# A change to a kernel

A Trainium2 kernel in raw Bass. Each change is traced through the code before it is run; then its result is given, and at the end why.

## The inputs

From the reference program:

~~~python
kernel_name = 'mk_flamingo_gated_d2_seqx_r8_c0b0f7'
~~~

The reference program's inputs, by name, type and shape:

~~~text
x: float32 [64, 64, 256]
ctx_512: float32 [64, 64, 64]
g_xattn: float32 [2]
g_ffn: float32 [2]
L0_ffn_gate_w: float32 [64, 256]
L0_ffn_gu_w: float32 [64, 128, 256]
L0_ffn_dp_w: float32 [64, 256, 64]
L0_ffn_sh_gate_w: float32 [64, 256]
L0_ffn_sh_up_w: float32 [64, 256]
L0_ffn_sh_down_w: float32 [256, 64]
L0_ffn_sh_gate1_w: float32 [1, 256]
L1_xattn_Wc: float32 [256, 256]
L1_xattn_bc: float32 [256]
L1_ffn_w_fc: float32 [1024, 256]
L1_ffn_w_proj: float32 [256, 1024]
~~~

## The kernel

This version passes the check below. Parts that the changes do not touch are left out, as marked.

~~~python
import numpy as np
import concourse.bass as bass
from concourse import mybir
ALU = mybir.AluOpType
ACT = mybir.ActivationFunctionType
AX = mybir.AxisListType
F32 = mybir.dt.float32
F16 = mybir.dt.float16
BF16 = mybir.dt.bfloat16
I32 = mybir.dt.int32
RMAX = bass.bass_isa.ReduceOp.max
P = 128
# ... lines 13 to 18 left out
CH = 512
# ... lines 20 to 31 left out
HALF = (14, 18)
HT = HALF[0]
HX = max(HALF)
FROM = (0, HT, NT)
GT = 4
TILES = tuple(-(-(8 * n + E - 1) // GT) * GT for n in HALF)
TMAX = max(TILES)
NG = TILES[0] // GT
NGG = sum(TILES) // GT
# ... lines 41 to 68 left out
def attention_table():
# ... lines 70 to 76 left out
    for layer, (nk, d) in enumerate(LAYERS):
        put(f"ones{layer}", np.arange(nk)[None, :] % 2 == (r >= S))
        rp = 2 * P // nk
        put(f"part{layer}", (r % 64 // rp == np.arange(64 // rp)[None, :]) * (r % rp < 2 * d))
    return t
def route_columns():
    at, out = 0, {}
    for name, width in (("tri", P), ("ones", P), ("ident", P), ("eid", E), ("base", E), ("upto", E), ("below", E), ("part", E)):
# ... lines 85 to 87 left out
def route_table():
# ... lines 89 to 101 left out
    put("part", (r == np.arange(E)[None, :]) / P)
# ... lines 103 to 135 left out
def sweep(eng, step, last, lead=4):
# ... lines 137 to 141 left out
    for t in range(NT - 4, last + 1):
# ... lines 143 to 156 left out
def flamingo_block(nc, x_in, ctx, ctxT, gates, consts, wpairs, wsmall, wshdown, wc_in, bc_in, wfc_in, wproj_in, out):
# ... lines 158 to 264 left out
    W8X = ver[:, 0:8 * (HALF[1] - 16), :].rearrange("p (t k) a -> p t (k a)", k=8)
# ... lines 266 to 324 left out
    d_x, d_kd, d_ctx = ([sem(f"{n}{part}") for part in range(parts)] for n, parts in (("d_x", 3), ("d_kd", 2), ("d_ctx", 3)))
# ... lines 326 to 377 left out
    with nc.Block() as block:
# ... lines 379 to 385 left out
        ADDS = 8
# ... lines 387 to 395 left out
        def _(sp):
# ... lines 397 to 407 left out
            def keys(g, layer, first=0, last=None):
# ... lines 409 to 411 left out
                for k in range(first, last or nk):
# ... lines 413 to 415 left out
            def values(part, halves=(0, 1)):
                b0, b1 = PARTS[part]
                for half in halves:
                    sp.dma_start(V[half * S:(half + 1) * S, b0:b1, :], ctx[b0:b1].rearrange("b t c -> t b c")).then_inc(d_ctx[part], 16)
# ... lines 420 to 500 left out
            sp.wait_ge(M["cb"], ADDS * HT)
# ... lines 502 to 519 left out
        def _(pool):
            pool.memset(neghalf[:, :], -0.5).then_inc(half_set, 1)
            pool.memset(epsilon[:, :], EPS).then_inc(half_set, 1)
            pool.memset(ZERO, 0.0).then_inc(half_set, 1)
            pool.wait_ge(half_set, 3)
            def rstd(t, j, layer):
                n, l = STAT_BASE[layer] + t + 1, LNS[layer]
                pool.wait_ge(l["mv"], n)
                pool.tensor_tensor(ve[:, j, :], mv[:, j, 1:2], epsilon[:, :], ALU.add).then_inc(l["ve"], 1)
                pool.wait_ge(l["ve"], n)
                pool.tensor_tensor(rs[:, j, :], ve[:, j, :], neghalf[:, :], ALU.pow).then_inc(l["rs"], 1)
            def deviations(t, j):
                n = t + 5
                if inside(t + 4):
                    pool.wait_ge(LNA["mv"], STAT_BASE[2] + t + 5)
                if inside(t - 3):
                    pool.wait_ge(LND["mv"], t - 2)
                a, z = (j if inside(t + 4) else 3 - j), (3 - j if inside(t - 3) else j)
                at = slice(min(a, z), max(a, z) + 1, abs(z - a) or 1)
                k = 1 + (a != z)
                pool.tensor_tensor(ve[:, at, :], mv[:, at, 1:2], epsilon[:, :].unsqueeze(1).to_broadcast([P, k, 1]), ALU.add).then_inc(ve2, 1)
                pool.wait_ge(ve2, n)
                pool.tensor_tensor(rs[:, at, :], ve[:, at, :], neghalf[:, :].unsqueeze(1).to_broadcast([P, k, 1]), ALU.pow).then_inc(rs2, 1)
            def attention(layer, a):
                nk, d, npair, w, nmx, _ = attention_shape(layer)
                hk = nk // 2
                ones = cv(f"ones{layer}")
                if layer == 0:
                    pool.wait_ge(d_small, 16 * 3)
                else:
                    pool.wait_ge(M["gu"], NGG * GT)
                for j in range(2):
                    pool.memset(VD[j].rearrange("p b w -> p (b w)"), 0.0).then_inc(a["vd_set"], 1)
                for q in range(NXG):
                    pool.memset(XG[q].rearrange("p g w -> p (g w)"), 0.0).then_inc(a["vd_set"], 1)
                pool.wait_ge(a["vd_set"], 2)
                for j in range(2):
                    for b in range(2):
                        pool.tensor_copy(VD[j][:, b, :].rearrange("p (k w) -> p k w", k=nk)[:, :, d], ones).then_inc(a["vd_set"], 1)
                def step(t, q):
                    j = q % 2
                    if layer == 0 and inside(t - 1):
                        pool.wait_ge(whi_done, 2 * t)
                        stand_alone(pool, side_v)
                        pool.tensor_tensor(gu_view(t - 1, SW), stage[1 - j][0].rearrange("p m e i -> p e m i"), gu_view(t - 1, 0), ALU.subtract).then_inc(wlo_done, 1)
                    if layer == 0 and inside(t + 3):
                        rstd(t + 3, 1 - j, 0)
                    if layer == 1 and (inside(t + 4) or inside(t - 3)):
                        deviations(t, j)
                    if layer == 0 and inside(t + 1):
                        if known(t) and t in (-1, 3, 11):
                            pool.wait_ge(d_ctx[(-1, 3, 11).index(t)], 32)
                        if past(t, 1):
                            pool.wait_ge(a["pv_ready"], t)
                            stand_alone(pool, side_v)
                        pool.tensor_tensor(VD[1 - j].rearrange("p b (n h w) -> p (b n) h w", h=2, w=P // nk)[:, :, :, 0:d],
                                           V[:, bass.ds((t + 1) * 2, 2), :].rearrange("p b (n h d) -> p (b n) h d", h=2, d=d),
                                           ones[:, 0:2].unsqueeze(1).unsqueeze(3).to_broadcast([P, 2 * npair, 2, d]), ALU.mult).then_inc(a["vd_ready"], 1)
                    if layer == 0 and inside(t - 1):
                        pool.wait_ge(wlo_done, 2 * t - 1)
                        stand_alone(pool, side_v)
                        pool.wait_ge(a["vd_ready"], min(t + 2, NT) if known(t) else t + 2)
                        stand_alone(pool, side_v)
                        pool.tensor_tensor(RW[I:P, bass.ds(2 * t - 2, 2), KT * P:SW], stage[1 - j][1][I:P],
                                           RW[I:P, bass.ds(2 * t - 2, 2), KT * P:SW], ALU.subtract).then_inc(wlo_done, 1)
                        pool.wait_ge(wlo_done, 2 * t)
                        stand_alone(pool, side_v)
                if layer == 0:
                    sweep(pool, step, LAST[layer], 12)
                else:
                    for t in range(-3, LAST[layer] + 1):
                        if t == -3:
                            deviations(t - 1, 0)
                        if t >= 1:
                            for n in range(asked(t), min(asked(t) + 2, asked(t + 1))):
                                gather(8 * HT + n)
                        step(t, t % NKD)
                        if t == -3:
                            for i in range(2):
                                pool.wait_ge(d_ys[i], 16 * len(range(i, NGG, 2)))
# ... lines 600 to 606 stand in the diff
                    pool.wait_ge(got[n % NGOT], got_count(n % NGOT, n))
                if k == 0 and t >= NSLOT:
                    pool.wait_ge(M["cb"], ADDS * (t - NSLOT + 1))
                pool.indirect_dma_start(SLOTS[half_of(t)][t % NSLOT][:, k * H:(k + 1) * H], None, ys[half_of(t)],
                                        bass.IndirectOffsetOnAxis(ap=idx[:, t, k:k + 1], axis=0)).then_inc(got[n % NGOT], 16)
            attention(0, A[0])
            pool.wait_ge(A[0]["x_done"], NT)
            def batch_deviations(t):
                n, l = STAT_BASE[1] + t + LNB, LNS[1]
                pool.wait_ge(l["mv"], n)
                pool.tensor_tensor(ver[:, t:t + LNB, :], mvr[:, t:t + LNB, 1:2], epsilon[:, :].unsqueeze(1).to_broadcast([P, LNB, 1]), ALU.add).then_inc(l["ve"], LNB)
                pool.wait_ge(l["ve"], n)
                pool.tensor_tensor(rsr[:, t:t + LNB, :], ver[:, t:t + LNB, :], neghalf[:, :].unsqueeze(1).to_broadcast([P, LNB, 1]), ALU.pow).then_inc(l["rs"], LNB)
            batch_deviations(0)
            for t in range(NT):
                if t in (1, 3, 5):
                    batch_deviations((t + 1) // 2 * LNB)
                pool.wait_ge(R_["lo"], t + 1)
                pool.wait_ge(R_["place"], place_at("index", t))
                for n in range(t * 8, t * 8 + 8):
                    if n >= NSENT:
                        pool.wait_ge(sent[n % NSENT], 16 * (n // NSENT))
                    pool.indirect_dma_start(xs[half_of(t)], bass.IndirectOffsetOnAxis(ap=at_row[:, t, n % 8:n % 8 + 1], axis=0), ROW[t % NROW], None).then_inc(sent[n % NSENT], 16)
            for i in range(NSENT):
                pool.wait_ge(sent[i], sent_count(i, NT))
            pool.wait_ge(M["wt"], 1)
            pool.memset(KDS[:, :, :].rearrange("p b t -> p (b t)"), 0.0).then_inc(kd_zero, 1)
            pool.wait_ge(M["ix"], IX_DONE)
            for i in range(2):
                pool.wait_ge(d_ys[i], 16 * len(range(i, NG, 2)))
            for n in range(8 * HT):
                gather(n)
            attention(1, A[1])
            def rounded_x(c):
                cc, uu = CX[c % NCX], UX[c % NCX]
                pool.wait_ge(F["sx_ready"], c)
                pool.wait_ge(F["c_done"], c + 1)
                pool.tensor_tensor(uu, uu, cc, ALU.add).then_inc(F["u_done"], 1)
                pool.wait_ge(F["u_done"], c + 1)
                pool.tensor_tensor(X8[:, :, c * CH:(c + 1) * CH], uu.rearrange("p (k t) -> p k t", k=KT),
                                   cc.rearrange("p (k t) -> p k t", k=KT), ALU.subtract).then_inc(F["x8_ready"], 1)
            for c in range(1, NCH):
                rounded_x(c)
        @block.scalar
        def _(act):
            def weight_magnitudes(n):
                act.wait_ge(F["was"], 3)
                if n >= 2:
                    act.wait_ge(F["w8_ready"], n - 1)
                src = (WF, WP)[n // 2][:, (n % 2) * 2 * CH:(n % 2 + 1) * 2 * CH]
                act.activation(CW8[n % 2], src, ACT.Abs, scale=FS[:, 18 + n // 2:19 + n // 2]).then_inc(F["wabs"], 1)
            act.wait_ge(d_small, 16 * 3)
            act.activation(tg[:, :], gate[:, :], ACT.Tanh).then_inc(tanh_done, 1)
            def attention(layer, a):
                nk, d, npair, w, nmx, nsc = attention_shape(layer)
                act.wait_ge(a["vd_set"], 6 + NXG)
                def exps(t, j, n):
                    if past(t, 2):
                        act.wait_ge(a["pv_ready"], t - 1)
                    act.wait_ge(a["sc_ready"], t * npair + n + 1)
                    act.activation(EX[4 * j + n], bank[4 + n], ACT.Exp, scale=d ** -0.5).then_inc(a["ex_ready"], 1)
                def step(t, q):
                    j = q % 2
                    if layer == 1 and known(t) and t == 0:
                        for i in range(2):
                            act.wait_ge(d_ys[i], 16 * len(range(i, NGG, 2)))
                    if inside(t):
                        for n in range(npair // 2):
                            exps(t, j, n)
                    if inside(t + 2):
                        act.wait_ge(a["t1_ready"], t + 3)
                        act.copy(Q1[j], bank[0].rearrange("p (g s) -> p g s", g=G)).then_inc(a["q_ready"], 1)
                    if inside(t):
                        for n in range(npair // 2, npair):
                            exps(t, j, n)
                    if inside(t - 1):
                        act.wait_ge(a["pv_ready"], t)
                        act.copy(PVS.rearrange("p g (b s) -> p g b s", b=2),
                                 bank[1].rearrange("p (b g s) -> p g b s", b=2, g=G)).then_inc(a["pvs_ready"], 1)
                    if inside(t + 1):
# ... lines 687 to 819 left out
        def _(dve):
# ... lines 821 to 863 left out
            def weight_rounding(n):
                part = slice((n % 2) * 2 * CH, (n % 2 + 1) * 2 * CH)
                src = (WF, WP)[n // 2][:, part]
                dst = (WF8, WP8)[n // 2].rearrange("p k f -> p (k f)")[:, part]
# ... lines 868 to 870 left out
            def attention(layer, a):
# ... lines 872 to 901 left out
                def short_keys(t, q):
# ... lines 903 to 906 left out
                    for n in range(nk // 4):
                        mm = dve.tensor_scalar(K16[q % 2][:, :, n * 2 * S:(n + 1) * 2 * S], KD[q], cv(f"part{layer}")[:, n:n + 1], None, ALU.mult)
# ... lines 909 to 943 left out
                def second_step(t, q):
# ... lines 945 to 977 left out
                    if inside(t + 4):
                        if t + 4 >= HT:
                            dve.wait_ge(M["cb"], ADDS * (t + 5))
# ... lines 981 to 1123 left out
            def own_places(h):
                own = P1[:, FROM[h]:FROM[h + 1], :]
                dve.scalar_tensor_tensor(own, OFF[:, h:h + 1, :].to_broadcast([P, HALF[h], E]), float(P), own, ALU.mult, ALU.add).then_inc(M["ix"], 1)
# ... lines 1127 to 1153 left out
                dve.wait_ge(M["key"], 7 * n + 7)
                for i in range(2):
                    mm = dve.max(K8B[:, t + i, :], KB[:, i, :])
                mm.then_inc(M["key8"], 1)
            flat = lambda v: v.rearrange("p t k -> p (t k)")
            def bias_rows():
                dve.memset(BROW[32:64], 0.0).then_inc(M["wt8"], 1)
                dve.memset(BROW[64:BK], 0.0).then_inc(M["wt8"], 1)
                dve.memset(one16, 1.0).then_inc(M["wt8"], 1)
                dve.wait_ge(d_late, 16 * 2)
                dve.tensor_copy(bias_part, bc).then_inc(M["wt8"], 1)
                dve.wait_ge(M["wt8"], BIAS_FROM + 4)
                dve.tensor_copy(BROW[32:33], bias_part).then_inc(M["wt8"], 1)
                dve.tensor_tensor(bc, bc, bias_part, ALU.subtract).then_inc(M["wt8"], 1)
                dve.wait_ge(M["wt8"], BIAS_FROM + 6)
                dve.tensor_copy(bias_part, bc).then_inc(M["wt8"], 1)
                dve.wait_ge(M["wt8"], BIAS_FROM + 7)
                dve.tensor_copy(BROW[64:65], bias_part).then_inc(M["wt8"], 1)
                dve.tensor_tensor(bc, bc, bias_part, ALU.subtract).then_inc(M["wt8"], 1)
                dve.wait_ge(M["wt8"], BIAS_FROM + 9)
                dve.tensor_copy(BROW[96:97], bc).then_inc(M["wt8"], 1)
                dve.wait_ge(M["wt8"], BIAS_FROM + 10)
                dve.memset(BROW[0:32], 0.0).then_inc(M["wt8"], 1)
            def shares(n):
                step = 2 ** 23 + 2 ** 22
                if n == 0:
                    dve.wait_ge(M["key8"], NT // 2)
                    dve.tensor_scalar(flat(W8), flat(K8A), float(step), None, ALU.add).then_inc(M["wt8"], 1)
                    dve.wait_ge(M["wt8"], 1)
                    dve.tensor_scalar(flat(W8), flat(W8), float(step), None, ALU.subtract).then_inc(M["wt8"], 1)
                if n == 1:
                    dve.wait_ge(M["wt8"], 2)
                    for i, key in enumerate((K8A, K8B)):
                        dve.scalar_tensor_tensor(flat(key), flat(key), 0.25, flat(W8), ALU.subtract, ALU.subtract).then_inc(M["wt8"], 1)
                if n == 2:
                    dve.wait_ge(M["wt8"], 4)
                    dve.scalar_tensor_tensor(flat(K8A), flat(K8B), 2.0 ** -17, flat(K8A), ALU.mult, ALU.add).then_inc(M["wt8"], 1)
                    dve.wait_ge(M["wt8"], 5)
                    dve.tensor_reduce(SUW, K8A, AX.X, ALU.add).then_inc(M["wt8"], 1)
                if n == 3:
                    dve.wait_ge(M["wt8"], 6)
                    dve.reciprocal(SUW, SUW).then_inc(M["wt8"], 1)
                    dve.wait_ge(M["wt8"], 7)
                    dve.tensor_scalar(SUW, SUW, tg[:, 2:3], None, ALU.mult).then_inc(M["wt8"], 1)
                    dve.wait_ge(M["wt8"], 8)
                    dve.tensor_tensor(W8, K8A, SUW.unsqueeze(2).to_broadcast([P, NT, 8]), ALU.mult).then_inc(M["wt"], 1)
            def beside(g):
                if g == NG + 9:
                    bias_rows()
                if g < NHALF:
                    own_places(g)
                elif g < NHALF + 8:
                    for t in range(4 * (g - NHALF), 4 * (g - NHALF) + 4):
                        own_first8(t)
                elif g == NHALF + 8:
                    own_index()
                elif NHALF + 9 <= g < NHALF + 9 + NT:
                    n = g - NHALF - 9
                    (keys_of, keys_first8)[n % 2](n // 2)
                elif NHALF + 9 + NT <= g < NHALF + 11 + NT:
                    for n in range(2):
                        shares(2 * (g - NHALF - 9 - NT) + n)
                elif g == NHALF + 11 + NT:
                    dve.wait_ge(M["wt"], 1)
                    dve.tensor_copy(W8L, W8[:, HT:HT + 16, :]).then_inc(M["w8"], 1)
                    dve.tensor_copy(W8X, W8[:, HT + 16:NT, :]).then_inc(M["w8"], 1)
            def combine(m):
                t, n = m // ADDS, m % ADDS
                w = (W8[:, t, :] if t < HT else W8L[:, t - HT, :] if t < HT + 16 else W8X[:, t - HT - 16, :])
                rows = SLOTS[half_of(t)][t % NSLOT].rearrange("p (k h) -> p k h", k=8)
                if n == 0:
                    got_all(dve, t)
                    if t == HT:
                        dve.wait_ge(M["w8"], 2)
                else:
                    dve.wait_ge(M["cb"], m)
                dve.scalar_tensor_tensor(tile_x(t), rows[:, n, :], w[:, n:n + 1], tile_x(t), ALU.mult, ALU.add).then_inc(M["cb"], 1)
            def sums_beside(g, part):
                first, last = (min(max((4 * (g - NG - 8) + part + z) * HT * ADDS // (4 * (NGG - NG - 8)), 0), HT * ADDS) for z in range(2))
                for m in range(first, last):
# ... lines 1234 to 1240 stand in the diff
                dve.wait_ge(R_["tp"], NT + 2 * g + 2)
                if g >= 2:
                    dve.wait_ge(M["gu"], (g - 1) * GT)
                dve.tensor_copy(XTP[g % 2][:, 2:4], tpm[1]).then_inc(M["xd"], 1)
            turned_rows(0)
            for j in range(2):
                dve.memset(IL[j][I:P].rearrange("p q t -> p (q t)"), 0.0).then_inc(il_zero, 1)
            for g in range(NGG + 1):
                j = g % 2
                if g + 1 < NGG:
                    turned_rows(g + 1)
                sums_beside(g, 0)
                if g < NGG:
                    dve.wait_ge(M["gu"], (g + 1) * GT)
                    dve.wait_ge(M["sl"], g + 1)
                    if g >= 2:
                        dve.wait_ge(M["ih"], g - 1)
                        dve.wait_ge(M["il"], g - 1)
                    dve.tensor_tensor(IN[j], gub[j][I:P, :], SL[j], ALU.mult).then_inc(M["in"], 1)
                sums_beside(g, 1)
                if g >= 1:
                    i = g - 1
                    dve.wait_ge(M["dn"], i + 1)
                    if i >= 2:
                        dve.wait_ge(d_ys[i % 2], 16 * (i // 2))
                    dve.tensor_copy(YS[i % 2][:, 0:2, :], yb[i % 2][0]).then_inc(M["ye"], 1)
                sums_beside(g, 2)
                if g < NGG:
                    dve.wait_ge(M["ih"], g + 1)
                    if g >= 2:
                        dve.wait_ge(M["dn"], g - 1)
                    dve.tensor_copy(IH[j][I:P], IH[j][0:I]).then_inc(M["ih2"], 1)
                    dve.tensor_tensor(IL[j][0:I], IN[j].rearrange("p (q t) -> p q t", q=GT), IH[j][0:I], ALU.subtract).then_inc(M["il"], 1)
                beside(g)
                sums_beside(g, 3)
            attention(1, A[1])
            dve.wait_ge(F["am_done"], NT)
            biggest(FS[:, 0:1], AM[:, :], F["am_done"])
            spread(1, 2)
            dve.wait_ge(F["amx"], 2)
            dve.tensor_scalar(FS[:, 8:9], BACK[1][:, 0:1], 1.0 / FP8_MAX, 1e-6, ALU.mult, ALU.max).then_inc(F["ams"], 1)
            dve.wait_ge(F["ams"], 1)
            dve.reciprocal(FS[:, 11:12], FS[:, 8:9]).then_inc(F["ams"], 1)
            dve.wait_ge(F["ams"], 2)
            dve.tensor_scalar(FS[:, 17:18], FS[:, 11:12], GRID, None, ALU.mult).then_inc(F["ams"], 1)
            dve.tensor_tensor(FS[:, 16:17], FS[:, 8:9], FS[:, 9:10], ALU.mult).then_inc(F["ams"], 1)
            dve.wait_ge(F["ams"], 4)
            def round_x(c):
                cc, uu = CX[c % NCX], UX[c % NCX]
                halves = lambda ap: ap.rearrange("p (k t) -> p k t", k=KT)
                if c == 0:
                    quantise(XF[:, :, 0:CH], FS[:, 11:12], halves(cc), halves(uu), c, "")
                    dve.wait_ge(F["u_done"], 1)
                    dve.tensor_tensor(X8[:, :, 0:CH], halves(uu), halves(cc), ALU.subtract).then_inc(F["x8_ready"], 1)
                else:
                    dve.wait_ge(F["abs_ready"], c + 1)
                    dve.tensor_scalar(cc, cc, FLOOR, None, ALU.max).then_inc(F["c_done"], 1)
            def largest(c, half):
                n = 2 * c + half
                dve.wait_ge(F["h_ready"], n + 1)
                dve.tensor_reduce(HM[:, n:n + 1], bank8[:, half * FGRP * CH:(half + 1) * FGRP * CH], AX.X, ALU.max).then_inc(F["hm_done"], 1)
            for c in range(AHEAD):
                round_x(c)
            for c in range(NCH):
                largest(c, 0)
                if c + AHEAD < NCH:
                    round_x(c + AHEAD)
                largest(c, 1)
            dve.wait_ge(F["hm_done"], 2 * NCH)
            dve.tensor_reduce(FS[:, 6:7], HM[:, :], AX.X, ALU.max).then_inc(F["hr"], 1)
            spread(1, 3)
            dve.wait_ge(F["amx"], 3)
            dve.tensor_scalar(FS[:, 20:21], BACK[2][:, 0:1], 0.0, FS[:, 16:17], ALU.max, ALU.mult).then_inc(F["ams"], 1)
            dve.wait_ge(F["ams"], 5)
            dve.tensor_scalar(FS[:, 21:22], FS[:, 20:21], 1.0 / ROOT_MAX, 1e-3, ALU.mult, ALU.max).then_inc(F["ams"], 1)
            dve.wait_ge(F["ams"], 6)
            dve.reciprocal(FS[:, 20:21], FS[:, 21:22]).then_inc(F["ams"], 1)
            dve.wait_ge(F["ams"], 7)
            dve.tensor_tensor(FS[:, 22:23], FS[:, 20:21], FS[:, 16:17], ALU.mult).then_inc(F["fs"], 1)
            dve.tensor_scalar(FS[:, 15:16], FS[:, 21:22], FS[:, 21:22], FS[:, 10:11], ALU.mult, ALU.mult).then_inc(F["ams"], 1)
# ... lines 1321 to 1347 left out
        def _(pe):
# ... lines 1349 to 1353 left out
            def attention(layer, a):
# ... lines 1355 to 1359 left out
                def maxima(t, j, gp):
# ... lines 1361 to 1363 left out
                    last = [None, None]
                    for g in range(2 * gpu):
                        for b in range(2):
                            for r in range(2):
                                rows = slice(r * 64, (r + 1) * 64)
                                last[r] = pe.matmul(bank[2 + r][b * S:(b + 1) * S, g * hk * S:(g + 1) * hk * S],
                                                    Q1[j][rows, gp * 2 * gpu + g, b * S:(b + 1) * S], K16[j][rows, b, 0:hk * S],
                                                    start=True, stop=True)
                    for mm in last:
# ... lines 1373 to 1523 left out
            for h in range(NHALF):
                o = bank[5][:, h * E:(h + 1) * E]
                pe.matmul(o, ntf[0:E, h:h + 1].to_broadcast([E, P]), rcv("below")[0:E, :], start=True, stop=False)
                mm = pe.matmul(o, padf[0:E, h:h + 1].to_broadcast([E, P]), rcv("part")[0:E, :], start=False, stop=True)
# ... lines 1528 to 1688 left out
~~~

## The check

Each version is built for the chip and then run in the instruction-level simulator with its race detector on. The run must end, and the outputs must be finite and agree with the reference within bounds. A version can fail by a data race, a semaphore race, a deadlock, NaN or inf, wrong values, a read of memory that it has not written, or a refusal by the build. The simulator fills memory that was never written with NaN and refuses most reads of bytes that still belong to an earlier tile. The race detector takes semaphore waits and drains, with what follows from them, as order. Queue order serves between TensorE's matmuls and transposes, except in the row-tile case below; on another engine it does not order a compute instruction's write after an earlier compute instruction's read, whatever the distance. It also counts as data races, when nothing orders them, two engines on one PSUM bank and 32-partition quadrant, reads included; two matmuls from different row tiles of one tiling mode into one bank and quadrant; and two Pool instructions in which different Q7 cores both read or both write the same 16 partitions, the cores being counted from each operand's start partition. A wait on an engine's compute instruction covers its earlier compute instructions. Most reads of SBUF or PSUM bytes last written under another tensor's name are refused, padding included.

## Change 1, to the kernel above

~~~diff
--- before.py
+++ after.py
@@ -600,7 +600,7 @@
                         for n in range(asked(t) + (2 if t >= 1 else 0), asked(t + 1)):
                             gather(8 * HT + n)
             def asked(t):
-                return max(2 * (t + 3), 0) if t < 0 else min(7 + (8 * HALF[1] - 7) * t // 25, 8 * HALF[1])
+                return 0 if t < -2 else min(8 + ADDS * HALF[1] * (t + 1) // 29, ADDS * HALF[1])
             def gather(n):
                 t, k = n // 8, n % 8
                 if n >= NGOT:
@@ -1234,7 +1234,7 @@
                     combine(m)
             SUM_PARTS = 6
             def sums_within(t, part):
-                first, last = (min(max((SUM_PARTS * (t - 1) + part + z) * HALF[1] * ADDS // (SUM_PARTS * 27), 0), HALF[1] * ADDS) for z in range(2))
+                first, last = (min(max((SUM_PARTS * (t + 1) + part + z) * HALF[1] * ADDS // (SUM_PARTS * 29), 0), HALF[1] * ADDS) for z in range(2))
                 for m in range(first, last):
                     combine(HT * ADDS + m)
             def turned_rows(g):
~~~

### Trace

1. Hunk 1 rewrites `asked(t)`, which sets how many second-half gathers Pool has issued by step t. It touches `SLOTS`, `got[...]`, and the wait on `M["cb"]`. Hunk 2 rewrites the range in `sums_within(t, part)`, which sets which `combine(HT * ADDS + m)` DVE issues in each sixth of a step. It touches `M["cb"]`, the same slots and `tile_x`. No buffer or shape changes.

2. Coverage of the gathers. HALF[1] = 18 and ADDS = 8 give 144 gathers. Let F(k) = 144k // 29. The new `asked` is 0 at t = -3, 8 + (-5) = 3 at -2, 8 at -1, 12 at 0, 17 at 1 and 22 at 2. It is 142 at 26 and capped at 144 from 27. The loop's ranges join, so every n from 0 to 143 is issued once, provided `LAST[1]` is at least 26; `inside(t - 3)` needs steps beyond that.

3. Coverage of the sums. At part p the count is (6(t + 1) + p) * 144 // 174. It is 0 at (t = -1, p = 0), 4 at (0, 0), 9 at (1, 0), 139 at (27, 0) and 144 after part 5 of t = 27. Sums now begin at t = -1 instead of 1. The DVE call site is left out. `inside(t + 4)` in `second_step` makes steps from -4 meaningful, so negative trips should exist.

4. Does the DVE wait `dve.wait_ge(M["cb"], ADDS * (t + 5))` still find its combines? At t = 27 it asks for 256 = 112 + 144. Both the old and the new count reach 144 only in part 5 of t = 27 (143 before it). At t = 26 it asks for 136 in the second half, and the new count is 139 after the step. The new formula is never behind the old one before the end, so this wait is still met.

5. That wait also places the parts. Only DVE increments `M["cb"]` in `combine`, so a wait for 256 in step 27 ahead of part 5 would hang the passing kernel. With `sums_within` called on the step's own t, all six parts therefore precede the statistics of tile t + 4 in the step. The call lines are left out; this rests on the count.

6. What does Pool need before it issues more gathers? In step t it runs `deviations(t, j)`, which has `pool.wait_ge(LNA["mv"], STAT_BASE[2] + t + 5)`, the statistic of tile t + 4 from DVE step t. The remaining gathers come after `step(t, ...)`. Ahead of that wait Pool has issued `asked(t)` gathers, plus two more only for t >= 1.

7. What does DVE need? `combine` with n == 0 calls `got_all(dve, t)`, so a tile's first combine needs all eight of its gathers. The helper's body is not shown, but its name and use match that.

8. First trips. At t = -1, m = 0 to 3 need gathers 0 to 7. Pool issued up to `asked(-1)` = 8 at the end of step -2, so this is met. At t = 0, part 4 runs from (6 + 4) * 144 // 174 = 8 to 11 * 144 // 174 = 9, hence m = 8, the first combine of tile 15. It needs gathers 8 to 15. Before Pool's step 0 only 12 are issued, numbers 0 to 11, because the early two are excluded at t = 0.

9. Gathers 12 to 15 come after Pool's `step(0, 0)`, which stands at the wait for the statistic of tile 4. DVE issues that statistic after its part 4, where it waits for gathers 12 to 15. Each waits for the other.

10. Did the old pair avoid this? Old sums by the end of step t were 16t // 3: 5 at t = 1 needed 8 against 12 asked, 10 at t = 2 needed 16 against 17, and 26 at t = 5 needed 32 against 34. At t = 23, 122 needed 128 against 133. It stayed covered, which agrees with step 5.

11. A middle trip of the new pair. At t = 2, F(4) = 19 needs 24 and Pool has 22 + 2 = 24, just enough. At t = 5, F(7) = 34 needs 40, while Pool has 8 + 29 + 2 = 39. That trip would be one short as well.

12. Other hazards. Slot reuse keeps `pool.wait_ge(M["cb"], ADDS * (t - NSLOT + 1))`, and combines remain chained by `dve.wait_ge(M["cb"], m)`. Data order is unchanged. The new ordering problem is purely circular waiting, independent of timing. The forecast is a deadlock in step 0 of the second attention, between DVE's `got_all` for tile 15 and Pool's wait for `LNA["mv"]`. The remaining doubt is the hidden placement of the calls.

Verdict before the run: it deadlocks (chance of passing: 14 in 100).

### Result

The version deadlocked.

~~~text
DeadlockException: Deadlock detected!
simulate(): machine quiescent with 10 timeline(s) still parked — deadlock:
  Core 0: DVE waits for PL, PL waits for DVE.
  The program has branches, so an instruction said to be still to come may never run.
  Core 0: DVE is stuck at I-14527 (EventSemaphore, just before kernel.py:1230): sent0 (Sem111) is 1232 and must be >= 1248. PL I-6102 (DMACopy, kernel.py:610) would add 16, but comes 5 instructions after I-6092, where PL is stuck; 26 more instructions would add to it.
  Core 0: PL is stuck at I-6092 (TensorTensor, kernel.py:540): ln_mv (Sem140) is 68 and must be >= 69. DVE I-14533 (BNStatsAggregate, kernel.py:826) would add 1, but comes 5 instructions after I-14527, where DVE is stuck; 27 more instructions would add to it.
  Core 0: SP is stuck at I-3669 (DMACopy, kernel.py:414): sc_ready1 (Sem173) is 4 and must be >= 8. PE I-36298 (Matmult, kernel.py:1381) would add 1, but comes 31 instructions after I-36262, where PE is stuck; 27 more instructions would add to it.
  Core 0: ACT is stuck at I-9281 (TensorCopy, kernel.py:688): t2_ready1 (Sem171) is 2 and must be >= 3. PE I-36266 (Matmult, kernel.py:1427) would add 1, but comes 4
~~~

## Trying a fix

Steps 8 and 9 found it: DVE waits at the combine for sent0 (1232, needs 1248), Pool for ln_mv (68, needs 69, likely step 0). `asked(0)` must cover tile 15. Step 11's shortage, repeated at steps 8, 13 and 16, needs the higher base too.

~~~diff
--- before.py
+++ after.py
@@ -601,5 +601,5 @@
                             gather(8 * HT + n)
             def asked(t):
-                return 0 if t < -2 else min(8 + ADDS * HALF[1] * (t + 1) // 29, ADDS * HALF[1])
+                return 0 if t < -2 else min((8 if t < 0 else 12) + ADDS * HALF[1] * (t + 1) // 29, ADDS * HALF[1])
             def gather(n):
                 t, k = n // 8, n % 8
~~~

The base of 12 gives 16 gathers before Pool's step 0 and at least the tile-rounded need later: 41 for 40 at step 5, 56 at 8, 96 at 16, 136 at 24. Steps before 0 keep their counts. The new risk is the slot wait on `M["cb"]`: the lead is at most 14 gathers, which three slots would allow. Hidden call placement or slot aliasing could still bring a second fault. Chance of passing: 84 in 100.

The patched version passed the check.

The run confirms that the circular wait is gone; the patched version was not run on a chip. The patch cures the fault: Pool's gathers now precede DVE's need, and no wait is added. The change's sum schedule stays whole; only the gathers' base for t >= 0 rises. Shortages "repeated at steps 8, 13 and 16" also fell at 21 (119 for 120) and 24 (134 for 136), which the base covers. The slot count and the call placement were guessed from left-out lines.

## Why change 1 failed

The rule comes from the code: gathers that DVE needs before the increment that releases Pool must be issued ahead of Pool's wait in the same step. DVE's need is a whole tile, since `got_all` comes at its first combine. Before the change the sums began at step 1, where `asked(1)` was 12 and covered the 8 gathers needed even without the two that `if t >= 1:` lets go early. In the failing version two early gathers at step 0 would have made only 14 of the 16 needed. A chip would hang too, as the Trainium skill's hang guide says of unsatisfiable semaphore waits.

The trace in hindsight. The forecast was right. Steps 8 and 9 decided it, and they hold. Step 5 inferred the placement of the sums from a count, and step 7 the meaning of `got_all` from its name, both on left-out lines; the message confirms that DVE waits for a gather ahead of the BNStatsAggregate. The second shortage, 39 against 40 at t = 5 in step 11, was not run, as the program stops earlier; the patched version has 12 + 29 = 41 there before the early two, so it lacks it.

To carry over. When two engines' interleaved schedules are moved by formulas, compare at each step what the producer has issued before its own wait with what the consumer needs before the increment that releases it. Round the need up to whole tiles, and include the first trips where an extra allowance is switched off.
